# A change to a kernel

A Trainium2 kernel in raw Bass. Each change is traced through the code before it is run; then its result is given, and at the end why.

## The inputs

From the reference program:

~~~python
kernel_name = 'mk_gnn_preln_d2_gnn_r8_f19c20'
~~~

The reference program's inputs, by name, type and shape:

~~~text
x: float32 [6250, 128]
src: int32 [206250]
dst: int32 [206250]
edge_attr_64: float32 [206250, 64]
L0_gnn_W1: float32 [128, 128]
L0_gnn_b1: float32 [128]
L0_gnn_W2: float32 [128, 128]
L0_gnn_b2: float32 [128]
L1_gnn_u: float32 [64, 64]
L1_gnn_w1: float32 [256, 256]
L1_gnn_b1: float32 [256]
L1_gnn_w2: float32 [256, 256]
L1_gnn_b2: float32 [256]
L1_gnn_w3: float32 [256, 128]
L1_gnn_b3: float32 [128]
~~~

## The kernel

This version passes the check below. Parts that the changes do not touch are left out, as marked.

~~~python
import itertools
from contextlib import ExitStack
import concourse.bass as bass
from concourse import mybir
ALU = mybir.AluOpType
ACT = mybir.ActivationFunctionType
AX = mybir.AxisListType
F32 = mybir.dt.float32
F16 = mybir.dt.float16
I32 = mybir.dt.int32
I16 = mybir.dt.int16
P = 128
# ... lines 13 to 15 left out
NP = HI * P
# ... lines 17 to 32 left out
BP = BN // PN
TP = BP // 2
FETCHES = 2 * NB
AC = 10
AE = P * AC
# ... lines 38 to 44 stand in the diff
AK = 512 // AH
TURNS = AT // (AQ * AU)
UNITS_A = AU * TURNS
BW = 4
RB = 4
# ... lines 50 to 52 left out
EF = 64
HOT = AQ * AC * AW + EF - AW
# ... lines 55 to 61 left out
RA = AE // SR
RT = 2 * RA
NSR = RT * AH
SKIP = -(-OVER // SR)
LEAD = SKIP * SR - OVER
FAR = 1e6
ABOVE = 30000.0
CLIP = 1000
SC1 = 4096.0
TOP = 16384.0
EPS = 1e-5
# ... lines 73 to 79 stand in the diff
            return ctx.enter_context(nc.sbuf_tensor(name, shape, dt))
        def ps(name, shape, ctx):
            return ctx.enter_context(nc.psum_tensor(name, shape, F32))
        def sem(name, ctx=top):
            return ctx.enter_context(nc.semaphore(name))
# ... lines 85 to 91 left out
        ident = sb("ident", [P, P], F32)
# ... lines 93 to 95 left out
        rounds_i = sb("rounds_i", [1, 2], I32)
# ... lines 97 to 103 left out
        agg = sb("agg", [2 * EF, NP + AW], F32)
        b1_sb = sb("b1_sb", [P, 1], F32)
        class Chain:
            def __init__(self, eng, s):
                self.eng, self.s, self.n = eng, s, 0
            def step(self, ins):
                self.n += 1
                ins.then_inc(self.s, 1)
            def wait(self):
                self.eng.wait_ge(self.s, self.n)
            def link(self, ins):
                self.step(ins)
                self.wait()
            def reuse(self, k, depth):
                if k >= depth:
                    self.eng.wait_ge(self.s, self.n - depth + 1)
# ... lines 120 to 127 left out
        def gate(eng, s, value):
            eng.wait_ge(s, value)
            eng.sem_inc(s_gate, 1)
        def inverse_root(ch, y, root, d, t):
            ch.link(nc.vector.reciprocal(y, root))
            ch.link(nc.vector.tensor_tensor(t, y, y, ALU.mult))
            ch.link(nc.vector.tensor_tensor(t, t, d, ALU.mult))
            ch.link(nc.vector.tensor_scalar(t, t, -0.5, 1.5, ALU.mult, ALU.add))
            ch.link(nc.vector.tensor_tensor(y, y, t, ALU.mult))
        def fetch_codes(pool, start, start_i, ql, indices, fetched, r, i, h):
            nc.gpsimd.tensor_copy(start_i[:, h, :], start[:, bass.ds(i * 4 + 2 * h, 2)]).then_inc(indices, 1)
            gate(pool, indices, r * NB + i * 2 + (h + 1))
            for k in range(2):
                nc.gpsimd.indirect_dma_start(
                    out=ql[:, h, k, :, :].rearrange("p s t -> p (s t)"), out_offset=None, in_=ql_d,
                    in_offset=bass.IndirectOffsetOnAxis(ap=start_i[:, h, k:k + 1], axis=0)).then_inc(fetched[h], 16)
        def subtract_codes(pool, ql, fetched, relative, r, i, h):
            gate(pool, fetched[h], r * (NB // 2 * 32) + i * 32 + 32)
            nc.gpsimd.tensor_tensor(
                ql[:, h, :, :, 0], ql[:, h, :, :, 0],
                pcode[:, bass.ds(i * 4 + 2 * h, 2)].unsqueeze(2).to_broadcast([TP, 2, P]), ALU.subtract
            ).then_inc(relative, 1)
            gate(pool, relative, (r * NB + i * 2 + h) * 2 + 1)
            nc.gpsimd.tensor_scalar(ql[:, h, :, :, 0], ql[:, h, :, :, 0], float(CLIP), None, ALU.min
                                    ).then_inc(relative, 1)
        held = {}
        def hold_rounds(eng, name, s_most):
            eng.wait_ge(s_most, 1)
            held[name] = eng.value_load(rounds_i[0:1, 0:1], min_val=1, max_val=ROUNDS)
# ... lines 157 to 161 left out
        with ExitStack() as pre:
            adst = sb("adst", [AH, 2, AE], I32, pre)
            heads = sb("heads", [AH, RT], F32, pre)
            spread = sb("spread", [AH, RT, AH], F32, pre)
# ... lines 166 to 176 left out
        with ExitStack() as ph:
# ... lines 178 to 200 left out
            rnd = sb("rnd", [1, 1], F32, ph)
            cap = sb("cap", [1, AROUNDS], F32, ph)
# ... lines 203 to 207 left out
            ones = sb("ones", [AH, P], F32, ph)
# ... lines 209 to 214 left out
            arows = sb("arows", [P, AU, AQ, AC, EF], F32, ph)
            hot = sb("ahot", [P, AS, HOT], F32, ph)
            arel = hot[0:AH, :, :].rearrange("q s n -> q (s n)")[:, 0:2 * AE].rearrange("q (t e) -> q t e", t=2)
            relT = sb("relT", [P, AT, AC], F32, ph)
            iota_w = sb("iota_w", [P, AW], F32, ph)
# ... lines 220 to 225 stand in the diff
            next_p = small_p[:, 0, 0:HI]
            mx_p = small_p[0:1, 0, 64:64 + HI]
            rank_p = ps("rank_p", [P, 512], ph)
            norm_p = rank_p[:, 0:1]
            HEADS = ((0, tp[:, 0, :]), (512, tp[:, 1, :]), (1024, rank_p[:, P:P + NSR - 1024]))
# ... lines 231 to 236 stand in the diff
            s_edges = sem("s_edges", ph)
            s_iota = sem("s_iota", ph)
            s_targets = sem("s_targets", ph)
            s_const = sem("s_const", ph)
# ... lines 241 to 253 left out
            s_small_p = sem("s_small_p", ph)
# ... lines 255 to 263 left out
            s_dve = sem("s_dve", ph)
            s_pad = sem("s_pad1", ph)
            s_x = sem("s_x1", ph)
            s_shift = sem("s_shift", ph)
            s_w = sem("s_w1", ph)
# ... lines 269 to 274 stand in the diff
            s_loaded = [sem(f"s_loaded{k}", ph) for k in range(AU)]
            s_hot = sem("s_hot", ph)
            s_summed = sem("s_summed", ph)
            s_turn = sem("s_turn", ph)
            s_moved = sem("s_moved", ph)
# ... lines 280 to 287 left out
            s_lo = sem("s_lo1", ph)
            s_node = sem("s_node", ph)
            s_loops = sem("s_loops", ph)
            s_most = sem("s_most", ph)
# ... lines 292 to 298 stand in the diff
                with nc.allow_non_contiguous_dma(reason="one element of each row or tile, once"):
                    sp.dma_start(adst[0:AH - 1, 1, :], dst[AE - OVER:E - AE].rearrange("(q e) -> q e", e=2 * AE)[:, 0:AE]
                                 ).then_inc(s_adst, 16)
                    sp.dma_start(adst[1:AH, 0, :], dst[2 * AE - OVER:E].rearrange("(q e) -> q e", e=2 * AE)[:, 0:AE]
                                 ).then_inc(s_adst, 16)
                    sp.dma_start(adst[0:1, 0, :], dst[0:AE].rearrange("(q e) -> q e", q=1)).then_inc(s_adst, 16)
                    sp.dma_start(adst[AH - 1:AH, 1, :], dst[E - AE:E].rearrange("(q e) -> q e", q=1)).then_inc(s_adst, 16)
# ... lines 306 to 312 stand in the diff
                        with nc.allow_non_contiguous_dma(reason="the last edges, one per partition"):
                            sp.dma_start(to[0:ET, EC:EC + 1], of[P * EC:E].rearrange("(p c) -> p c", c=1)
                                         ).then_inc(s_edges, 16)
                def load_unit(r, i, k):
                    n = i * AU + k if r is None else (r * TURNS + i) * AU + k
                    if k == 0 and r is None:
                        at = max(i * (AU * AQ * AE) - OVER, 0)
                    elif k == 0:
                        at = sp.value_load(at_i[0:1, bass.ds(i, 1)], min_val=0, max_val=E - AE)
# ... lines 322 to 330 stand in the diff
                        for b in range(4):
                            load_nodes_part(b * 12, b * 12 + 12)
                        sp.wait_ge(s_pad, 1)
                        sp.dma_start(h[0:TAIL, HI - 1, :], x[(HI - 1) * P:N, :]).then_inc(s_x, 16)
                    elif n == AU + 2:
                        load_edges()
                    elif n == AU + 10:
                        rounds = attr_rounds(sp)
                sp.wait_ge(s_const, 4)
                with sp.If(rounds > 1):
                    with sp.Fori(1, rounds) as r:
                        with sp.Fori(0, TURNS) as i:
                            for k in range(AU):
# ... lines 344 to 349 left out
            def _(pool):
                nc.gpsimd.iota(rel[:, :], [[1, P]], base=0, channel_multiplier=-1,
                               allow_small_or_imprecise_dtypes=True).then_inc(s_iota, 1)
                nc.gpsimd.memset(ones[:, :], 1.0).then_inc(s_iota, 1)
                nc.gpsimd.iota(tgt[:, :], [[P, HI]], base=0, channel_multiplier=1,
                               allow_small_or_imprecise_dtypes=True).then_inc(s_targets, 1)
                nc.gpsimd.iota(at_i[:, :], [[AU * AQ * AE, TURNS]], base=-OVER, channel_multiplier=0,
# ... lines 357 to 363 stand in the diff
                nc.gpsimd.memset(agg[:, :], 0.0).then_inc(s_const, 1)
                nc.gpsimd.memset(cnt[:, HI:HI + 1], float(E)).then_inc(s_targets, 1)
                nc.gpsimd.memset(half[:, :], float(SR * NSR // 2 + LEAD - SR)).then_inc(s_targets, 1)
                nc.gpsimd.memset(qlpad[:, 0:PADC * 2:2], FAR).then_inc(s_pads, 1)
                nc.gpsimd.memset(qlpad[:, 1:PADC * 2:2], 0.0).then_inc(s_pads, 1)
                nc.gpsimd.iota(iota_mv[:, :], [[1, HI], [HI, PN]], base=0, channel_multiplier=0,
                               allow_small_or_imprecise_dtypes=True)
                nc.gpsimd.iota(iota_lo[:, :], [[1, P]], base=0, channel_multiplier=0,
                               allow_small_or_imprecise_dtypes=True)
                nc.gpsimd.iota(pcode[:, :], [[MV * TP, FETCHES]], base=0, channel_multiplier=MV,
                               allow_small_or_imprecise_dtypes=True)
                nc.gpsimd.iota(node_i[:, :, :], [[PN * TP, FETCHES], [1, PN]], base=0, channel_multiplier=PN,
                               allow_small_or_imprecise_dtypes=True).then_inc(s_node, 1)
                nc.gpsimd.iota(turn_n[:, :, :], [[0, FETCHES], [HI, PN]], base=0, channel_multiplier=0,
                               allow_small_or_imprecise_dtypes=True).then_inc(s_node, 1)
                for k in range(HI):
# ... lines 380 to 383 left out
                    nc.gpsimd.indirect_dma_start(
                        out=rows[:, k % (RB * SB), :], out_offset=None, in_=dst.rearrange("(r c) -> r c", c=1),
                        in_offset=bass.IndirectOffsetOnAxis(ap=row_i[:, k:k + 1], axis=0)).then_inc(s_rows[k // SB], 16)
                pool.wait_ge(s_bound, 3)
                nc.gpsimd.partition_all_reduce(bound[:, :], bound[:, :], P, bass.bass_isa.ReduceOp.max
                                               ).then_inc(s_bound, 1)
                pool.wait_ge(s_dis, 1)
                nc.gpsimd.tensor_scalar(sdis[:, :], dis[:, :], SC1, 0.0, ALU.mult, ALU.add).then_inc(s_sdis, 1)
# ... lines 392 to 397 left out
                for q, (k, n) in enumerate(SPLIT):
                    pool.wait_ge(s_hi, q + 1)
                    nc.gpsimd.tensor_tensor(g_lo[:, k:k + n, :], scaled[:, q % 2, 0:n, :], g_hi[:, k:k + n, :],
                                            ALU.subtract).then_inc(s_lo, 1)
# ... lines 402 to 405 left out
                pool.wait_ge(s_stored, 48)
                for h in range(2):
                    fetch_codes(pool, start_1, start_i1, ql_1, indices1, fetched1, 0, 0, h)
                    subtract_codes(pool, ql_1, fetched1, relative1, 0, 0, h)
# ... lines 410 to 423 stand in the diff
                        base_i[0:1, bass.ds(i * AU + k, 1), 0:AQ].rearrange("a u q -> a (u q)"),
                        engines=[mybir.EngineType.DVE], min_val=0, max_val=NP)
                    dve.wait_ge(s_summed, n + (AU + 1))
                    for q in range(AQ):
                        dve.wait_ge(s_moved, n * AQ + (q + AS * AQ))
                        nc.vector.tensor_tensor(agg[:, bass.ds(at[q], AW)], agg[:, bass.ds(at[q], AW)],
                                                agg_p[:, k % AS, q * EF:q * EF + AW], ALU.add).then_inc(s_moved, 1)
                nc.vector.memset(h[:, HI - 1, :], 0.0).then_inc(s_pad, 1)
                dve.sem_inc(s_moved, AS * AQ)
                dve.wait_ge(s_iota, 1)
                nc.vector.tensor_scalar(below[:, :], rel[:, :], -1.0, None, ALU.is_equal)
                nc.vector.tensor_scalar(corner[:, :], rel[:, :], float(P - 1), None, ALU.is_equal)
                nc.vector.tensor_scalar(ident[:, :], rel[:, :], 0.0, None, ALU.is_equal).then_inc(s_iota, 1)
                ch.step(nc.vector.memset(inv[:, :], 1.0 / SC1))
# ... lines 438 to 445 stand in the diff
                ch_h.link(nc.vector.tensor_copy(heads[0:1, SKIP:RA], adst[0:1, 0, LEAD:AE - OVER:SR]))
# ... lines 447 to 452 stand in the diff
                dve.wait_ge(s_const, 4)
# ... lines 454 to 470 stand in the diff
                        continue
                    if m == 0:
                        dve.wait_ge(s_x, 80)
                    if m < HI // SB:
                        for k in range(m * SB, (m + 1) * SB):
                            ch.step(nc.vector.bn_stats(stats[:, k, :], h[:, k, :]))
                    elif m == 7:
                        ch.wait()
                        for k in range(HI):
                            ch.step(nc.vector.bn_aggr(mean_var[:, k, :], stats[:, k, :]))
                        ch.wait()
                        nc.vector.tensor_scalar(var[:, :], mean_var[:, :, 1], EPS, None, ALU.add).then_inc(s_var, 1)
                    elif m == 19:
                        dve.wait_ge(s_root, 1)
                        inverse_root(ch, rstd[:, :], root[:, :], var[:, :], tmp[:, :])
                        nc.vector.scalar_tensor_tensor(out=shift[:, :], in0=mean_var[:, :, 0], scalar=-1.0,
                                                       in1=rstd[:, :], op0=ALU.mult, op1=ALU.mult).then_inc(s_shift, 1)
                    elif m == 9:
                        dve.wait_ge(s_node, 2)
                        ch.step(nc.vector.tensor_scalar(hi_n[:, :, :], node_i[:, :, :], P.bit_length() - 1, None,
                                                        ALU.logical_shift_right))
                        ch.link(nc.vector.tensor_scalar(node_i[:, :, :], node_i[:, :, :], P - 1, None, ALU.bitwise_and))
                        nc.vector.tensor_copy(loops[:, :, :, 1], node_i[:, :, :]).then_inc(s_loops, 1)
                        nc.vector.tensor_tensor(loops[:, :, :, 0], turn_n[:, :, :], hi_n[:, :, :], ALU.add
                                                ).then_inc(s_loops, 1)
                    elif m == 8:
                        dve.wait_ge(s_w, 32)
                        nc.vector.tensor_tensor(square[:, :], W1_sb[:, :], W1_sb[:, :], ALU.mult).then_inc(s_square, 1)
                        nc.vector.memset(ones_p[:, :], 1.0).then_inc(s_square, 1)
                    elif m == 10:
                        dve.wait_ge(s_edges, 64)
                        for n, c in EDGES:
                            ch.step(nc.vector.tensor_scalar(hi_i[0:n, c], src_i[0:n, c], 7, None, ALU.logical_shift_right))
                        ch.wait()
                        for n, c in EDGES:
                            ch.step(nc.vector.tensor_scalar(src_i[0:n, c], src_i[0:n, c], P - 1, None, ALU.bitwise_and))
                        ch.wait()
                    elif m == 11:
                        for n, c in EDGES:
                            ch.step(nc.vector.tensor_copy(ql[0:n, c, 1], src_i[0:n, c]))
                            nc.vector.scalar_tensor_tensor(out=ql[0:n, c, 0], in0=dst_i[0:n, c], scalar=float(HI),
                                                           in1=hi_i[0:n, c], op0=ALU.mult, op1=ALU.add
                                                           ).then_inc(s_codes, 1)
                        ch.wait()
                    elif m == 20:
                        dve.wait_ge(s_recounted, HI)
                        ch.link(nc.vector.tensor_scalar(cnt2[:, :], sign2[:, :], 0.5, SR / 2.0, ALU.mult, ALU.add))
                        nc.vector.tensor_tensor(cnt[:, 0:HI], cnt[:, 0:HI], cnt2[:, :], ALU.add).then_inc(s_first, 1)
                    elif m == 22:
# ... lines 520 to 522 left out
                        ch.link(nc.vector.tensor_tensor(deg[:, :], next_sb[:, :], cnt[:, 0:HI], ALU.subtract))
                        nc.vector.tensor_scalar(deg[:, :], deg[:, :], 1.0, 1.0, ALU.add, ALU.max).then_inc(s_var, 1)
                    elif m == 23:
                        dve.wait_ge(s_var, 2)
                        dve.wait_ge(s_root, 2)
                        inverse_root(ch, dis[:, :], droot[:, :], deg[:, :], dtmp[:, :])
                        dve.sem_inc(s_dis, 1)
                    elif m == 24:
# ... lines 531 to 533 left out
                        ch.link(nc.vector.tensor_tensor(pairT[:, :], nextT_p[:, PN - 1:P:PN], firstT[:, 0:P:PN],
                                                        ALU.subtract))
                        nc.vector.tensor_reduce(mxT[:, :], pairT[:, :], AX.X, ALU.max).then_inc(s_mxT, 1)
# ... lines 537 to 539 left out
                    elif m == 27:
                        dve.wait_ge(s_small_p, 8)
                        ch.link(nc.vector.tensor_reduce(mx[:, 0:1], mx_p[:, :], AX.X, ALU.max))
                        ch.link(nc.vector.tensor_scalar(mx[:, 0:1], mx[:, 0:1], float(P - 1 + PN), None, ALU.add))
                        ch.link(nc.vector.tensor_copy(most_i[:, :], mx[:, 0:1]))
                        nc.vector.tensor_scalar(rounds_i[:, 0:1], most_i[:, :], P.bit_length() - 1, None,
# ... lines 546 to 549 left out
                    elif m == 21:
                        dve.wait_ge(s_norm, 1)
                        ch_b = Chain(dve, s_bound)
                        ch_b.link(nc.vector.tensor_scalar(bound[:, :], b1_sb[:, :], -1.0, None, ALU.mult))
                        ch_b.link(nc.vector.tensor_tensor(bound[:, :], bound[:, :], b1_sb[:, :], ALU.max))
                        ch_b.link(nc.vector.scalar_tensor_tensor(out=bound[:, :], in0=norm[:, :], scalar=float(F) ** 0.5,
                                                                 in1=bound[:, :], op0=ALU.mult, op1=ALU.add))
                    elif m == 30:
                        dve.wait_ge(s_bound, 4)
                        ch_b.n = 4
                        ch_b.link(nc.vector.tensor_scalar(inv2[:, :], bound[:, :], 1.0 / TOP, 1e-30, ALU.mult, ALU.max))
                        nc.vector.reciprocal(scale2[:, :], inv2[:, :])
                    elif m == 36:
# ... lines 563 to 579 stand in the diff
            def _(act):
                def count_rows(b):
                    for k in range(b * SB, (b + 1) * SB):
                        if k >= CR:
# ... lines 584 to 603 left out
                for f, (t, c, n) in enumerate(AFILL):
                    act.wait_ge(s_aturned, f + 1)
                    nc.scalar.copy(relT[:, t:AT:2, c:c + n].rearrange("p q c -> p c q"),
                                   tp[:, f % 2, 0:n * AH].rearrange("p (c q) -> p c q", q=AH)
# ... lines 608 to 613 left out
                for t in range(2):
                    for k in range(AQ):
                        n, q = divmod(2 * k + t, AQ)
                        nc.scalar.copy(base_i[:, n::2, q], base_p[:, t * AH + k:(t + 1) * AH:AQ]).then_inc(s_base, 1)
# ... lines 618 to 666 left out
                for q in range(len(SPLIT)):
                    scale(q)
                hold_rounds(act, "act", s_most)
                act.wait_ge(s_h_d, 16 * -(-len(BATCH) // 4))
# ... lines 671 to 677 stand in the diff
                    gate(pe, s_moved, n * AQ + AQ)
# ... lines 679 to 699 stand in the diff
                pe.wait_ge(s_heads_f, 4)
                pe.wait_ge(s_akept, len(AFILL))
                for a, to in HEADS:
                    n = min(512, NSR - a)
# ... lines 704 to 710 stand in the diff
                        pe.wait_ge(s_heads_b, len(HEADS))
                        nc.tensor.matmul(norm_p[:, :], square[:, :], ones_p[:, :], start=True, stop=True
                                         ).then_inc(s_norm_p, 1)
                    elif m == 10:
                        rounds = attr_rounds(pe)
                    elif m == 21:
# ... lines 717 to 720 left out
                        nc.tensor.transpose(firstT_p[:, :], cnt[:, 0:HI], ident[:, :]).then_inc(s_small_p, 1)
                    elif m == 23:
                        pe.wait_ge(s_next, 1)
                        nc.tensor.transpose(nextT_p[:, :], next_sb[:, :], ident[:, :]).then_inc(s_small_p, 1)
                    elif m == 25:
                        pe.wait_ge(s_dis, 1)
                        pe.wait_ge(s_mxT, 1)
                        nc.tensor.transpose(disT_p[:, :], dis[:, :], ident[:, :]).then_inc(s_small_p, 1)
                        nc.tensor.transpose(mx_p[:, :], mxT[:, :], ident[0:HI, 0:HI]).then_inc(s_small_p, 1)
                    elif m == 28:
                        pe.wait_ge(s_startT, 16)
                        pe.wait_ge(s_disT, 1)
                        nc.tensor.transpose(start_p[:, :], startT[:, 0:TP * PN:PN], ident[0:FETCHES, 0:FETCHES]
                                            ).then_inc(s_small_p, 1)
                hold_rounds(pe, "pe", s_most)
                with pe.If(rounds > 1):
# ... lines 737 to 743 stand in the diff
        TURN = [NB - 2, NB - 1] + list(range(NB - 2))
        DONE = [BN * b // P for b in range(NB + 1)]
        UNITS = BG * GU
        WINDOWS = BG * GW
        M1, M2 = w1.shape[1] // P, w2.shape[1] // P
        assert M1 == M2 and DONE[NB] == HI
        KU = F + EF
# ... lines 751 to 763 left out
        with ExitStack() as first:
            code = sb("code", [P, 2, 2, BP, 2], F16, first)
            st = sb("st", [P, 2, GU, UP, P], F16, first)
# ... lines 767 to 777 left out
        assert cuts[-1] <= GU * UP * MV
# ... lines 779 to 781 left out
        w1u, dis_g = w1u[0:EF, :], dis_g[0:NB * 4, :]
# ... lines 783 to 785 left out
        u_sb = sb("u_sb", [EF, 1], F32)
# ... lines 787 to 795 left out
        with ExitStack() as ph:
# ... lines 797 to 862 left out
            def next_stage(eng, n):
                eng.drain()
                eng.sem_inc(s_stage, 1)
                eng.wait_ge(s_stage, 5 * n)
            class Rounds:
# ... lines 868 to 883 left out
                def gpsimd(self, pool, rounds):
                    def fetch(r, i, h):
                        gate(pool, self.turned, r * NB + i * 2 + (h + 1))
                        fetch_codes(pool, start_1, start_i1, ql_1, self.indices, self.fetched, r, i, h)
                    def subtract(r, i, h):
                        subtract_codes(pool, ql_1, self.fetched, self.relative, r, i, h)
                    def next_round(r):
                        nc.gpsimd.tensor_scalar(start_1[:, :], start_1[:, :], float(P), float(E), ALU.add, ALU.min
                                                ).then_inc(self.s_start, 1)
                        gate(pool, self.s_start, r + 2)
                    if self.layer == 1:
                        with pool.Fori(0, rounds) as r:
                            with pool.Fori(0, NB // 2 - 1) as i:
                                for h in range(2):
                                    fetch(r, i + 1, h)
                                    subtract(r, i + 1, h)
                            next_round(r)
                            for h in range(2):
                                fetch(r + 1, 0, h)
                                subtract(r + 1, 0, h)
                    else:
                        nc.gpsimd.tensor_copy(start_1[:, :], pstart[:, :]).then_inc(self.s_start, 1)
                        gate(pool, self.s_start, 1)
                        with pool.Fori(0, rounds) as r:
                            fetch(r, 0, 0)
                            with pool.Fori(0, NB // 2 - 1) as i:
                                fetch(r, i, 1)
                                subtract(r, i, 0)
                                fetch(r, i + 1, 0)
                                subtract(r, i, 1)
                            fetch(r, NB // 2 - 1, 1)
                            for h in range(2):
                                subtract(r, NB // 2 - 1, h)
                            next_round(r)
                def vector(self, dve, rounds, sums):
                    def group(r, b, j):
                        n = r * NW + b * (BG * GW) + j * GW
                        gate(dve, self.codes_ready, r * NB + b + 2)
                        for u in range(GU):
                            pairs = bass.ds(j * (GU * UP) + u * UP, UP)
                            dve.wait_ge(self.built, n + (u + 1) * UW)
                            for hot, iota, t, width in ((st, iota_lo, 1, P), (mv, iota_mv, 0, MV)):
                                ins = nc.vector.tensor_tensor(
                                    hot[:, bass.ds((b * BG + j) % 2, 1), u, :, :]
                                    .rearrange("p a w (n t) -> p (a w) n t", t=2),
                                    iota[:, :].rearrange("p (n t) -> p n t", t=2).unsqueeze(1)
                                    .to_broadcast([P, UP, width // 2, 2]),
                                    code[:, bass.ds(b % 2, 1), t, pairs, :].rearrange("p a w t -> p (a w) t")
                                    .unsqueeze(2).to_broadcast([P, UP, width // 2, 2]), ALU.is_equal)
                            ins.then_inc(self.hot_ready, 1)
                    def add_block(r, b):
                        dve.wait_ge(self.dense_done, r * NB + b + 2)
                        nc.vector.tensor_tensor(
                            sums[:, bass.ds(b * BN, BN)], sums[:, bass.ds(b * BN, BN)],
                            dense_p[:, bass.ds(b % 2, 1), 0:BN].rearrange("p b n -> p (b n)"), ALU.add
# ... lines 939 to 952 left out
                def scalar(self, act, rounds):
                    def take_codes(r, b):
                        gate(act, self.turned, r * NB + b + 3)
                        gate(act, self.hot_ready, (r * NB + b) * (BG * GU) + 1)
                        nc.scalar.copy(
                            code[:, bass.ds(b % 2, 1), :, :, :].rearrange("p a t w d -> p (a t w) d"),
                            code_p[:, :, :, :].rearrange("p t k w -> p (t k w)").unsqueeze(2)
                            .to_broadcast([P, 2 * BP, 2])).then_inc(self.codes_ready, 1)
                    def evict_block(r, b):
                        with act.Fori(0, BG) as j:
                            for k in range(GW):
                                gate(act, self.built, r * NW + b * (BG * GW) + j * GW + (2 * GW + k + 1))
                                nc.scalar.copy(
                                    adj[:, bass.ds(b % 2, 1), :, bass.ds(j * GN + k * WN, WN)]
# ... lines 967 to 978 left out
                def tensor(self, pe, rounds, g):
                    def turn_codes(r, b, h):
                        gate(pe, self.relative, r * (2 * NB) + b * 2 + 2)
                        gate(pe, self.codes_ready, r * NB + b + 1)
                        for k in range(2):
                            for t in range(2):
                                ins = nc.tensor.transpose(code_p[:, t, k, :], ql_1[:, h, k, :, t], ident[0:TP, 0:TP])
# ... lines 986 to 998 left out
                    def open_block(r, b):
                        gate(pe, self.evicted, r * NW + b * (BG * GW) + (BG * GW + 4))
                        gate(pe, self.taken, r * NB + b + 1)
# ... lines 1002 to 1034 left out
            general = [Rounds(1), Rounds(2)]
            block = ph.enter_context(nc.Block(no_gpsimd_drain=True))
            @block.sync
            def _(sp):
                def load_weights():
                    sp.dma_start(W_sb[:, :], W2).then_inc(s_w, 16)
                    sp.dma_start(w1a[:, :], w1[0:F, :]).then_inc(s_w, 16)
                    for t in range(2):
                        sp.dma_start(w1b[t * EF:(t + 1) * EF, :], w1[F:KU, :]).then_inc(s_w, 16)
                    sp.dma_start(w1u[:, :], w1[KU:KU + EF, :]).then_inc(s_w, 16)
# ... lines 1045 to 1047 left out
                    with nc.allow_non_contiguous_dma(reason="vectors, one element per partition"):
                        sp.dma_start(u_sb[:, :], u[0:1, :].rearrange("a n -> n a")).then_inc(s_w, 16)
                        sp.dma_start(c1_sb[:, :], c1.rearrange("(m p) -> p m", p=P)).then_inc(s_w, 16)
                        sp.dma_start(b2_row[:, :], b2.rearrange("(a n) -> a n", a=1).to_broadcast([P, F])
# ... lines 1052 to 1068 left out
                def load_across(e):
# ... lines 1070 to 1074 left out
                    for t in range(2):
                        sp.dma_start(across[t * EF:(t + 1) * EF, h, :],
                                     agg[(1 - t) * EF:(2 - t) * EF, b * BN:(b + 1) * BN]
# ... lines 1078 to 1085 left out
                sp.dma_start(b1_row[:, :], b1.rearrange("(a n) -> a n", a=1).to_broadcast([P, F])).then_inc(s_row, 16)
# ... lines 1087 to 1115 left out
            def _(pool):
                def add_half(e):
                    h = e % 2
                    pool.wait_ge(small_ready[h], 32 * (e // 2 + 1) + (16 if h else 0))
                    nc.gpsimd.tensor_scalar(out=h0[:, h, :, :], in0=h0[:, h, :, :], scalar1=0.5, scalar2=0.0,
                                            op0=ALU.mult, op1=ALU.add).then_inc(h_halved, 1)
                    pool.wait_ge(h_halved, e + 1)
                    nc.gpsimd.tensor_tensor(out=xt[0:GP, h, :, :], in0=xt[0:GP, h, :, :], in1=h0[:, h, :, :], op=ALU.add
# ... lines 1124 to 1150 left out
                with pool.If(rounds > 1):
                    next_stage(pool, 1)
                    general[0].gpsimd(pool, rounds)
# ... lines 1154 to 1156 left out
                    general[1].gpsimd(pool, rounds)
                    next_stage(pool, 5)
                    outputs()
                with pool.Else():
# ... lines 1161 to 1164 left out
                    for b in range(2, NB):
# ... lines 1166 to 1169 left out
                        for k in range(2):
                            nc.gpsimd.indirect_dma_start(
                                out=ql_1[:, h, k, :, :].rearrange("p s t -> p (s t)"), out_offset=None, in_=ql_d,
                                in_offset=bass.IndirectOffsetOnAxis(ap=start_i1[:, h, k:k + 1], axis=0)
# ... lines 1174 to 1177 left out
                        nc.gpsimd.tensor_tensor(
                            ql_1[:, h, :, 0:P - PN, 0], ql_1[:, h, :, 0:P - PN, 0],
                            pcode[:, b * 2:b * 2 + 2].unsqueeze(2).to_broadcast([TP, 2, P - PN]), ALU.subtract
                        ).then_inc(relative1, 1)
                        pool.wait_ge(relative1, b * 2 + 1)
                        nc.gpsimd.tensor_scalar(ql_1[:, h, :, 0:P - PN, 0], ql_1[:, h, :, 0:P - PN, 0], float(CLIP), None, ALU.min
# ... lines 1184 to 1186 left out
            def _(dve):
                def vectors():
                    nc.vector.tensor_scalar(scale_own[:, :], dis[:, :], inv[:, 0:1], None, ALU.mult).then_inc(s_ident, 1)
                    nc.vector.tensor_scalar(scale_next[:, :], dis[:, :], scale2[:, 0:1], None, ALU.mult
                                            ).then_inc(s_ident, 1)
                def small_vectors():
                    dve.wait_ge(s_small, 1)
                    dve.wait_ge(s_w, 16 * W_LOADS)
                    nc.vector.tensor_tensor(c1_sb[:, :], c1_sb[:, :], lin_p[:, 0, 0:M1], ALU.add).then_inc(s_c1, 1)
                    nc.vector.tensor_scalar(scale_out[0:GP, :], lin_p[0:GP, 1, 0:NB * 4], inv2[0:GP, 0:1], 0.5,
                                            ALU.mult, ALU.mult).then_inc(s_c1, 1)
                    nc.vector.tensor_scalar(b2_row[:, :], b2_row[:, :], 0.5, None, ALU.mult).then_inc(s_c1, 1)
                def add_bias(t):
# ... lines 1200 to 1205 left out
                    for k in range(DONE[t + 1] - c):
                        ins = nc.vector.scalar_tensor_tensor(
                            out=uv[:, t % 2, k, :], in0=lin_p[:, k, :], scalar=scale_own[:, c + k:c + k + 1],
                            in1=b1_row[:, :], op0=ALU.mult, op1=ALU.add)
                    ins.then_inc(u_ready, 1)
                def low(t):
                    c, n = DONE[t], DONE[t + 1] - DONE[t]
                    dve.wait_ge(hi_ready, t + 1)
                    nc.vector.tensor_tensor(g2[:, c:c + n, 1, :], uv[:, t % 2, 0:n, :], g2[:, c:c + n, 0, :],
                                            ALU.subtract).then_inc(lo_ready, 1)
                def join(e):
                    b, h = TURN[e], e % 2
                    dve.wait_ge(across_ready[h], 32 * (e // 2 + 1))
                    nc.vector.tensor_tensor(agg[:, b * BN:(b + 1) * BN], agg[:, b * BN:(b + 1) * BN],
                                            across[:, h, :], ALU.add).then_inc(joined, 1)
                def finish_halves(e, h):
# ... lines 1222 to 1224 left out
                    for z, a, z_ready, a_ready in ((z1, a1, z1_ready, a1_ready), (z2, a2, z2_ready, a2_ready)):
                        for i, (ks, cols) in enumerate(HALVES):
                            for q in range(M1):
                                dve.wait_ge(z_ready, (e + i) * M1 + (q + 1))
                                nc.vector.scalar_tensor_tensor(out=a[:, q, cols], in0=z[:, q, cols], scalar=SLOPE,
                                                               in1=z[:, q, cols], op0=ALU.mult, op1=ALU.max
                                                               ).then_inc(a_ready, 1)
                    for i, (ks, cols) in enumerate(HALVES):
                        dve.wait_ge(y_done, e + i + 1)
                        of = slice(ks[0], ks[-1] + 1)
                        nc.vector.tensor_tensor(xt[0:GP, h, of, :], xt[0:GP, h, of, :], ylast_p[i], ALU.add
                                                ).then_inc(y_added, 1)
                def finish(e):
                    b, h = TURN[e], e % 2
                    step = [0]
                    def link(ins):
                        step[0] += 1
                        ins.then_inc(s_chain, 1)
                        dve.wait_ge(s_chain, e * CHAIN + step[0])
# ... lines 1244 to 1247 left out
                    for k in range(GN4):
                        ins = nc.vector.scalar_tensor_tensor(
                            out=hl[0:GP, k, :], in0=lin_p[0:GP, k, :], scalar=scale_out[0:GP, b * 4 + k:b * 4 + k + 1],
                            in1=b2_row[0:GP, :], op0=ALU.mult, op1=ALU.add).then_inc(t_ready, 1)
                    dve.wait_ge(t_ready, (e + 1) * GN4)
                    dve.wait_ge(xh_ready, e + 1)
                    link(nc.vector.scalar_tensor_tensor(out=xt[0:GP, h, :, :], in0=hl[0:GP, :, :], scalar=0.0,
                                                        in1=xt[0:GP, h, :, :], op0=ALU.max, op1=ALU.add))
                    for k in range(GN4):
                        step[0] += 1
                        nc.vector.bn_stats(stats[0:GP, k, :], xt[0:GP, h, k, :]).then_inc(s_chain, 1)
                    dve.wait_ge(s_chain, e * CHAIN + step[0])
                    for k in range(GN4):
                        step[0] += 1
                        nc.vector.bn_aggr(mean_var[0:GP, k, :], stats[0:GP, k, :]).then_inc(s_chain, 1)
                    dve.wait_ge(s_chain, e * CHAIN + step[0])
                    nc.vector.tensor_scalar(var[0:GP, :], mean_var[0:GP, :, 1], EPS, None, ALU.add
                                            ).then_inc(var_ready, 1)
                    dve.wait_ge(root_ready, e + 1)
                    link(nc.vector.reciprocal(rstd[0:GP, :], root[0:GP, :]))
                    link(nc.vector.tensor_tensor(tmp[0:GP, :], rstd[0:GP, :], rstd[0:GP, :], ALU.mult))
                    link(nc.vector.tensor_tensor(tmp[0:GP, :], tmp[0:GP, :], var[0:GP, :], ALU.mult))
                    link(nc.vector.tensor_scalar(tmp[0:GP, :], tmp[0:GP, :], -0.5, 1.5, ALU.mult, ALU.add))
                    link(nc.vector.tensor_tensor(rstd[0:GP, :], rstd[0:GP, :], tmp[0:GP, :], ALU.mult))
# ... lines 1272 to 1286 left out
                    dve.sem_inc(s_chain, CHAIN - step[0])
# ... lines 1288 to 1291 left out
                nc.vector.tensor_copy(ident16[:, :], ident[:, :]).then_inc(s_ident, 1)
# ... lines 1293 to 1342 left out
            def _(act):
                def take_codes(b):
# ... lines 1345 to 1347 left out
                    nc.scalar.copy(
                        code[:, b % 2, :, :, :].rearrange("p t w d -> p (t w) d"),
                        code_p[:, :, :, :].rearrange("p t k w -> p (t k w)").unsqueeze(2)
                        .to_broadcast([P, 2 * BP, 2])).then_inc(codes_ready, 1)
# ... lines 1352 to 1695 left out
~~~

## The check

Each version is built for the chip and then run in the instruction-level simulator with its race detector on. The run must end, and the outputs must be finite and agree with the reference within bounds. A version can fail by a data race, a semaphore race, a deadlock, NaN or inf, wrong values, a read of memory that it has not written, or a refusal by the build. The simulator fills memory that was never written with NaN and refuses most reads of bytes that still belong to an earlier tile.

## Change 1, to the kernel above

~~~diff
--- before.py
+++ after.py
@@ -38,7 +38,10 @@
 AT = -(-E // AE)
 OVER = AT * AE - E
 AH = AT // 2
-AW = 44
+AB = AC // 2
+AV = 29
+AO = 15
+AW = AO + AV
 AQ = 3
 AU = 6
 AS = 3
@@ -73,7 +76,7 @@
 ROUNDS = -(-E // P) + 1
 AROUNDS = -(-NP // AW)
 assert RA * SR == AE and SKIP < RA and 0 < LEAD < SR and 1024 < NSR <= 1408 and NP < ABOVE
-assert OVER % AC == 0 and 0 < OVER < AE and TURNS * AQ * AU == AT and AU % AS == 0
+assert OVER % AB == 0 and P * AB < OVER < AE and 2 * AB == AC and TURNS * AQ * AU == AT and AU % AS == 0
 def build(nc, x, src, dst, attr, W1, b1, W2, b2, u, w1, c1, w2, c2, w3, c3, out):
     with ExitStack() as top:
         def sb(name, shape, dt, ctx=top):
@@ -220,6 +223,8 @@
             base_i = sb("base_i", [1, UNITS_A, BW], I32, ph)
             at_i = sb("at_i", [1, TURNS], I32, ph)
             base_q = sb("base_q", [AH, 2], F32, ph)
+            reach_q = sb("reach_q", [AH, 2], F32, ph)
+            reach = sb("reach", [1, 1], F32, ph)
             tp = ps("tp1", [P, 2, 512], ph)
             agg_p = ps("agg_p", [P, AS, 512], ph)
             small_p = ps("small_p", [P, 2, 512], ph)
@@ -231,6 +236,7 @@
             last_p = small_p[0:1, 0, 256:256 + AT]
             firstT_p, nextT_p, disT_p = (small_p[0:HI, 1, k * P:(k + 1) * P] for k in range(3))
             base_p = small_p[0:1, 1, 0:AT]
+            reach_p = small_p[0:1, 0, 0:AT]
             start_p = small_p[0:TP, 1, 3 * P:3 * P + FETCHES]
             s_h = sem("s_h1", ph)
             s_h_d = sem("s_h_d", ph)
@@ -269,6 +275,7 @@
             s_adst = sem("s_adst", ph)
             s_base = sem("s_base", ph)
             s_arel = sem("s_arel", ph)
+            s_reach = sem("s_reach", ph)
             s_aturned = sem("s_aturned", ph)
             s_akept = sem("s_akept", ph)
             s_rounds = sem("s_rounds", ph)
@@ -292,7 +299,7 @@
             AFILL = [(t, c, min(AK, AC - c)) for t in range(2) for c in range(0, AC, AK)]
             def attr_rounds(eng):
                 eng.wait_ge(s_rounds, 1)
-                return eng.value_load(rounds_i[0:1, 1:2], min_val=1, max_val=AROUNDS)
+                return eng.value_load(rounds_i[0:1, 1:2], min_val=1, max_val=AROUNDS + 1)
             block = ph.enter_context(nc.Block(no_gpsimd_drain=True))
             @block.sync
             def _(sp):
@@ -306,7 +313,7 @@
                 def load_nodes_part(a, b):
                     sp.dma_start(h[:, a:b, :], x[a * P:b * P, :].rearrange("(c p) f -> p c f", p=P)).then_inc(s_x, 16)
                 def load_edges():
-                    sp.wait_ge(s_arel, 2)
+                    sp.wait_ge(s_arel, 4)
                     sp.wait_ge(s_heads_p, len(HEADS))
                     for to, of in ((dst_i, dst), (src_i, src)):
                         sp.dma_start(to[:, 0:EC], of[0:P * EC].rearrange("(p c) -> p c", p=P)).then_inc(s_edges, 16)
@@ -322,9 +329,9 @@
                     gate(sp, s_summed, n + 1)
                     for q, m in ((0, 1), (1, AQ - 1)) if k == 0 else ((0, AQ),):
                         first = at if k == 0 and q == 0 else i * (AU * AQ * AE) + ((k * AQ + q) * AE - OVER)
-                        sp.dma_start(arows[:, k, q:q + m, :, :].rearrange("p q c f -> p q (c f)"),
-                                     attr[bass.ds(first, m * AE), :].rearrange("(q p c) f -> p q (c f)", q=m, p=P)
-                                     ).then_inc(s_loaded[k], 16)
+                        sp.dma_start(arows[:, k, q:q + m, :, :].rearrange("p q (s c) f -> p (q s) (c f)", s=2),
+                                     attr[bass.ds(first, m * AE), :]
+                                     .rearrange("(q p c) f -> p q (c f)", q=m * 2, p=P)).then_inc(s_loaded[k], 16)
                 for n in range(UNITS_A):
                     load_unit(None, n // AU, n % AU)
                     if n == AU - 1:
@@ -357,7 +364,7 @@
                                allow_small_or_imprecise_dtypes=True).then_inc(s_const, 1)
                 nc.gpsimd.iota(iota_w[:, :], [[1, AW]], base=0, channel_multiplier=0,
                                allow_small_or_imprecise_dtypes=True).then_inc(s_const, 1)
-                nc.gpsimd.iota(cap[:, :], [[AW, AROUNDS]], base=0, channel_multiplier=0,
+                nc.gpsimd.iota(cap[:, :], [[AW, AROUNDS]], base=-AO, channel_multiplier=0,
                                allow_small_or_imprecise_dtypes=True).then_inc(s_const, 1)
                 pool.wait_ge(s_const, 1)
                 nc.gpsimd.memset(at_i[:, 0:1], 0).then_inc(s_const, 1)
@@ -410,14 +417,14 @@
             @block.vector
             def _(dve):
                 ch = Chain(dve, s_dve)
-                def make_hot(r, i, k):
+                def make_hot(r, i, k, width):
                     n = (r * TURNS + i) * AU + k
                     dve.wait_ge(s_summed, n + 4)
                     nc.vector.tensor_tensor(
-                        hot[:, k % AS, 0:AQ * AC * AW].rearrange("p (e n) -> p e n", n=AW),
-                        iota_w[:, :].unsqueeze(1).to_broadcast([P, AQ * AC, AW]),
+                        hot[:, k % AS, 0:AQ * AC * AW].rearrange("p (e n) -> p e n", n=AW)[:, :, 0:width],
+                        iota_w[:, 0:width].unsqueeze(1).to_broadcast([P, AQ * AC, width]),
                         relT[:, bass.ds((i * AU + k) * AQ, AQ), :].rearrange("p q c -> p (q c)")
-                        .unsqueeze(2).to_broadcast([P, AQ * AC, AW]), ALU.is_equal).then_inc(s_hot, 1)
+                        .unsqueeze(2).to_broadcast([P, AQ * AC, width]), ALU.is_equal).then_inc(s_hot, 1)
                 def add_unit(r, i, k):
                     n = (r * TURNS + i) * AU + k
                     _, at = nc.values_load_multi_w_load_instructions(
@@ -438,8 +445,10 @@
                 dve.wait_ge(s_adst, 64)
                 ch.link(nc.vector.tensor_copy(base_q[:, :], adst[:, :, 0]))
                 for t in range(2):
-                    nc.vector.tensor_scalar(arel[:, t, :], adst[:, t, :], base_q[:, t:t + 1], None, ALU.subtract
-                                            ).then_inc(s_arel, 1)
+                    nc.vector.tensor_scalar(arel[:, t, 0:AE // 2], adst[:, t, 0:AE // 2], base_q[:, t:t + 1], None,
+                                            ALU.subtract).then_inc(s_arel, 1)
+                    nc.vector.tensor_scalar(arel[:, t, AE // 2:AE], adst[:, t, AE // 2:AE], base_q[:, t:t + 1],
+                                            float(AO), ALU.subtract, ALU.subtract).then_inc(s_arel, 1)
                 ch_h = Chain(dve, s_heads_f)
                 ch_h.link(nc.vector.tensor_copy(heads[:, :].rearrange("q (t k) -> q t k", t=2), adst[:, :, 0:AE:SR]))
                 ch_h.step(nc.vector.memset(heads[0:1, 0:SKIP], ABOVE))
@@ -447,6 +456,10 @@
                 ch_h.step(nc.vector.tensor_tensor(
                     spread[:, :, :], heads[:, :].unsqueeze(2).to_broadcast([AH, RT, AH]),
                     ident[0:AH, 0:AH].unsqueeze(1).to_broadcast([AH, RT, AH]), ALU.mult))
+                dve.wait_ge(s_arel, 4)
+                ch.link(nc.vector.tensor_tensor(reach_q[:, :], arel[:, :, AE // 2 - 1], arel[:, :, AE - 1], ALU.max))
+                nc.vector.scalar_tensor_tensor(out=reach_q[:, :], in0=arel[:, :, AE // 2], scalar=-1000.0,
+                                               in1=reach_q[:, :], op0=ALU.mult, op1=ALU.max).then_inc(s_reach, 1)
                 dve.wait_ge(s_targets, 3)
                 nc.vector.tensor_scalar(tgt[:, :], tgt[:, :], -0.5, None, ALU.add).then_inc(s_halfway, 1)
                 dve.wait_ge(s_small_p, 2)
@@ -454,17 +467,25 @@
                 ch.link(nc.vector.tensor_reduce(mx[:, 1:2], last_p[:, :], AX.X, ALU.max))
                 ch.link(nc.vector.tensor_scalar(cap[:, :], cap[:, :], mx[:, 1:2], None, ALU.is_le,
                                                 ALU.add, accum_out=rnd[:, :]))
-                nc.vector.tensor_copy(rounds_i[:, 1:2], rnd[:, :]).then_inc(s_rounds, 1)
+                ch.link(nc.vector.tensor_reduce(reach[:, :], reach_p[:, :], AX.X, ALU.max))
+                ch.link(nc.vector.scalar_tensor_tensor(out=rnd[:, :], in0=reach[:, :], scalar=float(AV), in1=rnd[:, :],
+                                                       op0=ALU.is_ge, op1=ALU.mult))
+                nc.vector.tensor_scalar(rounds_i[:, 1:2], rnd[:, :], 1.0, None, ALU.add).then_inc(s_rounds, 1)
                 dve.wait_ge(s_akept, len(AFILL))
-                ch.link(nc.vector.memset(relT[0:OVER // AC, 1, :], FAR))
-                ch.link(nc.vector.memset(hot[:, :, AQ * AC * AW:HOT], 0.0))
-                make_hot(0, 0, 0)
-                make_hot(0, 0, 1)
+                ch.step(nc.vector.memset(relT[:, 1, 0:AB], FAR))
+                ch.link(nc.vector.memset(relT[0:(OVER - P * AB) // AB, 1, AB:AC], FAR))
+                ch.step(nc.vector.memset(hot[:, :, AQ * AC * AW:HOT], 0.0))
+                for k in range(AS):
+                    ch.step(nc.vector.memset(hot[:, k, 0:AQ * AC * AW].rearrange("p (q c n) -> p q c n", c=AC, n=AW)
+                                             [:, :, 0:2, AV:AW], 0.0))
+                ch.wait()
+                make_hot(0, 0, 0, AV)
+                make_hot(0, 0, 1, AV)
                 dve.wait_ge(s_base, 2 * AQ)
                 dve.wait_ge(s_const, 5)
                 for n in range(UNITS_A):
                     if n + 2 < UNITS_A:
-                        make_hot(0, (n + 2) // AU, (n + 2) % AU)
+                        make_hot(0, (n + 2) // AU, (n + 2) % AU, AV)
                     add_unit(0, n // AU, n % AU)
                     m = n - 2 * AU
                     if m < 0:
@@ -563,17 +584,25 @@
                         rounds = attr_rounds(dve)
                         hold_rounds(dve, "dve", s_most)
                 with dve.If(rounds > 1):
+                    dve.wait_ge(s_moved, UNITS_A * AQ + AS * AQ)
+                    nc.vector.memset(agg[:, :], 0.0).then_inc(s_turn, 1)
+                    nc.vector.tensor_scalar(relT[:, :, AB:AC], relT[:, :, AB:AC], float(AO), None, ALU.add
+                                            ).then_inc(s_turn, 1)
+                    nc.vector.tensor_scalar(iota_w[:, :], iota_w[:, :], float(-AW), None, ALU.add).then_inc(s_turn, 1)
+                    nc.vector.tensor_scalar(base_i[:, :, 0:AQ], base_i[:, :, 0:AQ], -AW, None, ALU.add
+                                            ).then_inc(s_turn, 1)
+                    dve.wait_ge(s_turn, 4)
                     with dve.Fori(1, rounds) as r:
                         nc.vector.tensor_scalar(iota_w[:, :], iota_w[:, :], float(AW), None, ALU.add).then_inc(s_turn, 1)
                         nc.vector.tensor_scalar(base_i[:, :, 0:AQ], base_i[:, :, 0:AQ], AW, NP, ALU.add, ALU.min
                                                 ).then_inc(s_turn, 1)
-                        gate(dve, s_turn, r * 2)
+                        gate(dve, s_turn, r * 2 + 4)
                         with dve.Fori(0, TURNS) as i:
-                            make_hot(r, i, 0)
-                            make_hot(r, i, 1)
+                            make_hot(r, i, 0, AW)
+                            make_hot(r, i, 1, AW)
                             for k in range(AU):
                                 if k + 2 < AU:
-                                    make_hot(r, i, k + 2)
+                                    make_hot(r, i, k + 2, AW)
                                 add_unit(r, i, k)
                 dve.wait_ge(s_moved, UNITS_A * AQ + AS * AQ)
             @block.scalar
@@ -671,7 +700,7 @@
             @block.tensor
             def _(pe):
                 pe.sem_inc(s_summed, AU)
-                def sum_unit(r, i, k):
+                def sum_unit(r, i, k, general):
                     n = (r * TURNS + i) * AU + k
                     gate(pe, s_loaded[k], (r * TURNS + i + 1) * (32 if k == 0 else 16))
                     gate(pe, s_hot, n + 1)
@@ -679,21 +708,28 @@
                     for q in range(AQ):
                         for c in range(AC):
                             e = (q * AC + c) * AW
+                            if general:
+                                to, width = q * EF, EF
+                            else:
+                                to, width = q * EF + c // AB * AO, AW if c < 2 else AV
                             t = c % 2 * EF
-                            ins = nc.tensor.matmul(agg_p[t:t + EF, k % AS, q * EF:(q + 1) * EF], arows[:, k, q, c, :],
-                                                   hot[:, k % AS, e:e + EF], start=(c < 2), stop=(c >= AC - 2))
+                            ins = nc.tensor.matmul(agg_p[t:t + EF, k % AS, to:to + width], arows[:, k, q, c, :],
+                                                   hot[:, k % AS, e:e + width], start=(c < 2), stop=(c >= AC - 2))
                     ins.then_inc(s_summed, 1)
                 pe.wait_ge(s_iota, 3)
                 for f, (t, c, n) in enumerate(AFILL):
-                    pe.wait_ge(s_arel, t + 1)
+                    pe.wait_ge(s_arel, 2 * (t + 1))
                     if f >= 2:
                         pe.wait_ge(s_akept, f - 1)
                     for k in range(n):
                         ins = nc.tensor.transpose(tp[:, f % 2, k * AH:(k + 1) * AH],
-                                                  arel[:, t, :].rearrange("q (p c) -> q c p", c=AC)[:, c + k, :],
+                                                  arel[:, t, :].rearrange("q (s p c) -> q s c p", s=2, c=AB)
+                                                  [:, (c + k) // AB, (c + k) % AB, :],
                                                   ident[0:AH, 0:AH])
                     ins.then_inc(s_aturned, 1)
+                pe.wait_ge(s_reach, 1)
                 for t in range(2):
+                    nc.tensor.transpose(reach_p[:, t * AH:(t + 1) * AH], reach_q[:, t:t + 1], ident[0:AH, 0:AH])
                     nc.tensor.transpose(last_p[:, t * AH:(t + 1) * AH], arel[:, t, AE - 1:AE], ident[0:AH, 0:AH])
                     nc.tensor.transpose(base_p[:, t * AH:(t + 1) * AH], base_q[:, t:t + 1], ident[0:AH, 0:AH]
                                         ).then_inc(s_small_p, 1)
@@ -704,7 +740,7 @@
                     nc.tensor.matmul(to[:, 0:n], ones[:, :], spread[:, :, :].rearrange("q r m -> q (r m)")[:, a:a + n],
                                      start=True, stop=True).then_inc(s_heads_p, 1)
                 for n in range(UNITS_A):
-                    sum_unit(0, n // AU, n % AU)
+                    sum_unit(0, n // AU, n % AU, False)
                     m = n - 2 * AU
                     if m == 9:
                         pe.wait_ge(s_square, 2)
@@ -737,7 +773,7 @@
                     with pe.Fori(1, rounds) as r:
                         with pe.Fori(0, TURNS) as i:
                             for k in range(AU):
-                                sum_unit(r, i, k)
+                                sum_unit(r, i, k, True)
                 pe.wait_ge(s_norm_p, 1)
         operand_ctx.close()
         GP, GN4 = BN // 4, 4
~~~

### Trace

1. Hunks in order.
- Constants: AB=5, AV=29, AO=15, AW=44 as before; assert altered.
- New SBUF `reach_q` [AH,2], `reach` [1,1]; PSUM view `reach_p = small_p[0:1, 0, 0:AT]`; semaphore `s_reach`.
- `attr_rounds` max_val is AROUNDS+1.
- `load_edges` waits `s_arel` 4.
- attr DMA layout split in halves s=2.
- `cap` iota base -AO.
- `make_hot` takes `width`.
- `arel` written in four instructions; second halves less AO.
- DVE computes `reach_q` from `arel`.
- `rounds_i` formula; `relT` FAR memsets; `hot` memsets.
- `If(rounds > 1)` prologue; `s_turn` offset 4.
- `sum_unit` takes `general`; matmul columns and widths.
- PE transposes of `arel`, `reach_q`.

2. Sizes. E is left out. `1024 < NSR <= 1408` with NSR = 2·RA·AH, and AT a multiple of 18. `b * 12` loads and HI-1 give HI=49, N about 6250. AT=TURNS·18; AH ≤ 128. `last_p` at 256:256+AT fits 512, so AT ≤ 256. With E=160000: AT=125, not a multiple of 18. With E=137500+: AT=108, AH=54. With E=160000<…, AT=126 needs E>160000. For E=100000, AT=79, no. With OVER>640: E=200000 gives AT=157, no. AV=29 for 640 edges suggests degree near 25 to 32; E=160000 fails, E of about 206 000 would give AT=162. AT ≤ 256 holds, so `reach_p` (0:AT) and `last_p` (256:) are disjoint columns of bank 0 of `small_p`.

3. `s_arel` counts. Four increments, all DVE, in order t0a, t0b, t1a, t1b. PE waits `2 * (t + 1)`: 2, then 4. SP waits 4. DVE waits 4 before reading `arel` for `reach_q`. Each value is met by one order only, as the VectorE queue is strict FIFO. `load_edges` presumably overwrites the `adst` space; its wait now covers all four reads.

4. `reach_q`. First write is `ch.link`, so the second instruction (in1=`reach_q`) waits. It increments `s_reach`; PE waits `s_reach` 1 before the transposes. In sorted `dst`, `arel[:, :, AE//2]` = offset of edge 640 minus 15; negative gives a large value, which forces general rounds. Tile t=1, q=0 and t=0, q=0 are overlapping tiles with real data; all of `adst` is written by four DMAs, waited at 64.

5. `reach_p` reads. PE order per t: reach, last, base with `.then_inc(s_small_p, 1)` on base. The Trainium skill, "TensorE: Matmul & The Clock Gate", states that matmuls end in program order, so `s_small_p` ≥ 2 covers both reach transposes. DVE waits `s_small_p` 2, then reduces `last_p` and `reach_p`, both bank 0. ACT copies `base_p` from bank 1: another bank. Later writers of bank 0: `next_p` (0:HI) and `mx_p` (64:), which overlap `reach_p`. The `next_p` write sits under `m == 21` (lines left out). PE passes `attr_rounds(pe)` at m == 10, which waits `s_rounds`; that increment follows the linked `reach` reduce. So PE is ordered after the read. `HEADS` uses `tp` and `rank_p`, not `small_p`. That suspicion ends at the `s_rounds` wait.

6. `rounds_i`. `rnd` = (reach ≥ 29)·rnd, linked; then `rnd + 1` into I32. With reach < 29, rounds=1. Otherwise rounds = count + 1, count of j with 44j − 15 ≤ max(last−15), so 44j ≤ true last offset; at most AROUNDS, matching max_val AROUNDS+1.

7. `hot` aliases `arel`. New question: do the `hot` memsets overwrite `arel` before its readers finish? DVE's own reads: the first is linked; the second `reach_q` instruction has later `ch.link` waits and `s_small_p` 2 (PE waited on `s_reach`) in between. PE reads: AFILL transposes are covered by `s_akept`, and `last_p` transposes by `s_small_p` 2. Both waits stand before the memsets. `arel` writes were waited at `s_arel` 4.

8. `relT` memsets. `ch.step(memset(relT[:, 1, 0:AB]))`, then link on columns AB:AC: disjoint columns, both after `s_akept`. Which tile overlaps? `adst[0,0]` = edges 0:AE; `adst[0,1]` = edges AE−OVER onward; tile index 2q+t = 1, first OVER edges are duplicates. First half (640 edges) all FAR as OVER > 640; the remainder (OVER−640)/5 partitions. The mapping edge = s·640 + p·5 + c matches the transpose view `q (s p c)` and the DMA view: source `(q p c)` with q = m·2, c = AE·m/(2m·128) = 5; destination `p (q s) (c f)`: q stride AC·EF, s stride 5·EF, mergeable. Runs of 5·64 floats agree on both sides. The memset partition count depends on E; start is partition 0. `ch.wait()` precedes `make_hot`.

9. `hot` coverage in the narrow path. `make_hot` writes columns 0:29 of each 44-wide group. Matmul reads: c<2 width 44 (29:44 zeroed by the new memset, for every slot k and q), c≥2 width 29. No unwritten column is read; old `arel` bytes in 29:44 of c≥2 are skipped. The memsets are stepped and waited; PE is ordered through `s_hot`, incremented later on DVE. Memset regions: tail AQ·AC·AW:HOT and 29:44 are disjoint.

10. PSUM accumulation. For q, c=0 (partitions 0:64) and c=1 (64:128) start, writing q·64 to q·64+44. c=2,4 (even) and c=3: offset 0, width 29. c=5..9: offset 15, columns 15:44. All within the started range, so they add where bits are set. The Trainium skill, "PSUM — Partial Sum Buffer", states that a start clears bits over the bank for the quadrants written, not the data; group q finishes before q+1 starts, so the sums of q stay. `add_unit` reads q·64 to q·64+44, all written. Second-half value: arel−15 = j lands in column 15+j, the true offset. The last matmul c=9 has stop; c=8 stop covers 15:44 only, while start covered 0:44. If the simulator tracked groups by range this could matter; the skill says `last_mm` has no effect.

11. General path (only if rounds > 1). DVE waits `s_moved` at UNITS_A·AQ + AS·AQ: all adds done, before `memset(agg)`. `relT` += 15 (FAR stays large); its last reader `make_hot` is on DVE, earlier; PE's sums and the `s_summed` waits in `add_unit` order it. `iota_w`, `base_i` −44; wait `s_turn` 4; r=1 adds 44, gate 6 = 4+2; r=2 gate 8. Width 44 rewrites all of `hot`; EF-wide reads spill to the next group or the zero tail, extra columns unread. Rounds r=1..count cover windows 0..count−1. `tensor_scalar` on I32 `base_i` with −AW is the same form as the existing add with an immediate; values near −44 are exact in fp32.

12. Neighbours. `tgt` instruction follows `reach_q` and touches other memory. `s_turn` has no printed other user. `s_reach` gets one increment, one wait. Deadlock: PE waits `s_reach` after AFILL; DVE issues it before waiting `s_small_p`, with only `s_arel` ahead. No cycle. Space growth is a few bytes.

13. Weighing. No printed line leaves an unordered pair, an unwritten read or a miscount. The riskiest new access is DVE's read of `reach_p` against the later `next_p` write in the same bank, closed by `attr_rounds(pe)` waiting `s_rounds`; next is the `hot` memset over `arel`, closed by `s_small_p` 2 and `s_akept`. Residual risk lies in the altered assert on OVER and the narrow stop ranges. The forecast is a pass.

Verdict before the run: it passes the check (chance of passing: 72 in 100).

### Result

The version passed the check. It also gave the right result on a Trainium2 chip.

## Why change 1 passed

A near version failed with a data race:

~~~text
PsumBankConflict: PSUM bank conflict (core 0): Activation READ(small_p) and the earlier DVE READ(small_p) both use PSUM bank 6, partitions 0-31, and nothing orders them: the earlier instruction is DVE instruction #20 and engine Activation is only synchronized with DVE instructions through #16.
Prior Instruction I-658 : DVE TensorReduce wait:S[s_dve]>=5 out=[dt.float32@reach_set:[[1, 1], [1, 1]]] in=[dt.float32@small_p_set+674:[[1024, 1], [1, 162]]] op=AluOpType.max axis=AxisListType.X  update:S[s_dve]++1
Current Instruction I-4047 : ACT TensorCopy wait:S[s_small_p]>=2 out=[dt.int32@base_i_set:[[216, 1], [8, 27]]] in=[dt.float32@small_p_set+512:[[1024, 1], [3, 27]]]  update:S[s_base]++1
~~~

From that version to this one:

~~~diff
--- before.py
+++ after.py
@@ -237,5 +237,5 @@
             firstT_p, nextT_p, disT_p = (small_p[0:HI, 1, k * P:(k + 1) * P] for k in range(3))
             base_p = small_p[0:1, 1, 0:AT]
-            reach_p = small_p[0:1, 1, AT:2 * AT]
+            reach_p = small_p[0:1, 0, 0:AT]
             start_p = small_p[0:TP, 1, 3 * P:3 * P + FETCHES]
             s_h = sem("s_h1", ph)
~~~

The exposed place is the bank of the new view `reach_p`. DVE and ACT are both released by `s_small_p` at 2 and then read `small_p` with nothing ordering one against the other: DVE reduces `reach_p`, ACT copies `base_p` into `base_i`. The deciding rule, from the Trainium skill, "PSUM — Partial Sum Buffer": two engines on one bank × 32-partition quadrant collide, read against read and disjoint columns included.

`reach_p = small_p[0:1, 0, 0:AT]` keeps DVE in the first bank of `small_p`, beside `last_p`, while `base_p = small_p[0:1, 1, 0:AT]` leaves ACT alone in the second. That split already protected the `last_p` reduce.

The near version had `small_p[0:1, 1, AT:2 * AT]`. Its message shows I-658 (DVE, into `reach`) reading 162 elements from offset 674 = 512 + 162, and I-4047 (ACT, into `base_i`) reading from 512: disjoint columns, both bank 6, partitions 0-31. ACT is synchronized with DVE only through #16; the reduce is #20. Message and skill agree. By the skill a chip would raise `PSUM_COLLISION` if the reads overlap in time (not run).

The later writers of the first bank, `mx_p` and likely `next_p`, come after `attr_rounds(pe)` waits `s_rounds`, incremented after the linked `reach` reduce.

The trace in hindsight. Step 5 decided it: ACT's `base_p` is "another bank" than `reach_p`, and `s_rounds` orders later writers. Step 13 ranked the `next_p` write riskiest, not the ACT read.

Step 5: "The `next_p` write sits under `m == 21`" rests on left-out lines.

Step 2: "`b * 12` loads and HI-1 give HI=49" is sound (48 + 1), but E was left open after several trial values; the message gives AT = 162, so AH = 81, `reach_p` 0:162, `last_p` 256:418, disjoint. "AT ≤ 256" came from assuming the fit. "Degree near 25 to 32" was a guess and is off: AT = 162 with the assert on OVER puts E between 206,080 and 206,720, about 33 edges per node.

Step 3's "presumably" is a guess. Step 8's partition count needed OVER, and so E, left open in step 2. Step 12's "with only `s_arel` ahead" leaves out the printed DVE waits on `s_iota` and `s_adst`; neither depends on PE, so its conclusion of no cycle stands.

The run settles the assert on OVER and the narrow stop ranges. Whether the `rounds > 1` path of step 11 ran is not shown.

To carry over. When a change adds a PSUM view read by one engine, list every other engine that touches the same bank × quadrant after the same semaphore wait; disjoint columns and read-only access do not keep them apart.
